# A change to a kernel

A Trainium2 kernel in raw Bass. Each change is traced through the code before it is run; then its result is given, and at the end why.

## The inputs

From the reference program:

~~~python
kernel_name = 'mk_adaln_ffn_d2_seqx_r8_23f270'
~~~

The reference program's inputs, by name, type and shape:

~~~text
x: float32 [2, 512, 128]
cond_1024: float32 [2, 128]
mask_Bx1x1xS_ff0: float32 [2, 1, 1, 512]
L0_cond_c_attn_w: float32 [128, 384]
L0_cond_c_attn_b: float32 [384]
L0_cond_c_proj_w: float32 [128, 128]
L0_cond_c_proj_b: float32 [128]
L0_cond_uk_w: float32 [128, 128]
L0_cond_uk_b: float32 [128]
L0_cond_uv_w: float32 [128, 128]
L0_cond_uv_b: float32 [128]
L0_ffn_expert_tokens: float32 [8, 128]
L0_ffn_W1: float32 [8, 128, 512]
L0_ffn_b1: float32 [8, 512]
L0_ffn_W2: float32 [8, 512, 512]
L0_ffn_b2: float32 [8, 512]
L0_ffn_W3: float32 [8, 512, 128]
L0_ffn_b3: float32 [8, 128]
L1_cond_weight: float32 [1, 128, 128, 1]
L1_ffn_gate_w: float32 [128, 8]
L1_ffn_c_fc: float32 [8, 128, 512]
L1_ffn_fc_bias: float32 [8, 1, 512]
L1_ffn_c_proj: float32 [8, 512, 128]
L1_ffn_proj_bias: float32 [8, 1, 128]
~~~

## The kernel

This version passes the check below. Parts that the changes do not touch are left out, as marked.

~~~python
from contextlib import ExitStack
import concourse.bass as bass
from concourse import mybir
ALU = mybir.AluOpType
ACT = mybir.ActivationFunctionType
F32 = mybir.dt.float32
BF16 = mybir.dt.bfloat16
F16 = mybir.dt.float16
I32 = mybir.dt.int32
U32 = mybir.dt.uint32
AX_X = mybir.AxisListType.X
P = 128
B, S, D = 2, 512, 128
R = S // P
H, HD = 16, 8
G = 4
NG = H // G
KC = S // P
E = 8
HID = 512
HC = HID // P
# ... lines 22 to 31 left out
NB = (2 * B * S + E * (P - 1)) // P
# ... lines 33 to 37 left out
W_UP = 128.0
DOWN = 1.0 / (IN_UP * W_UP)
PRODUCTS = ((0, 0), (0, 1), (1, 0))
# ... lines 41 to 49 stand in the diff
    3 * E * HC + 6, 3 * E * HC + 6 + E)
N_ROWS = ROW_IMG + B
def score_units():
# ... lines 53 to 57 left out
UNITS = score_units()
# ... lines 59 to 62 left out
def build(nc, x, cond, mask, attn_w, attn_b, proj_w, proj_b, uk_w, uk_b, uv_w, uv_b,
          et, W1, b1, W2, b2, W3, b3, l1w, gate_w, c_fc, fc_b, c_proj, pr_b, out):
    ctx = ExitStack()
    with ctx:
# ... lines 67 to 72 left out
        x0_d = dram("x0_slots", (E * SLOTS0, 2 * D), F16)
        y0_d = dram("y0_slots", (NB * P, D), F32)
        x1_d = dram("x1_slots", (DUMP1 + P, D), F32)
# ... lines 76 to 83 stand in the diff
        a_sb = sb("a_sb", [P, B, R, D])
        a16_sb = sb("a16_sb", [P, B, R, 2, D], F16)
        ident = sb("ident", [P, P])
        identh = sb("identh", [P, P], F16)
        identb = sb("identb", [P, P], BF16)
        tri = sb("tri", [P, P], BF16)
# ... lines 90 to 99 left out
        bidx = sb("bidx", [1, NB, E])
# ... lines 101 to 128 left out
        with ExitStack() as at:
# ... lines 130 to 152 left out
            onT = sb("onT", [P, B, R, P], F32, at)
            aT = sb("aT", [P, B, R, P], F32, at)
            pimg = sb("pimg", [P, 2, S], F32, at)
            mrow = sb("mrow", [3 * G, 2, S], BF16, at)
            on_sb = sb("on_sb", [P, 2, H, HD], F32, at)
            mA = sb("mA", [P, B, KC, H], F32, at)
            qa = sb("qa", [MAX_ROW, 2, G, S], BF16, at)
            ka = sb("ka", [MAX_ROW, 2, G, IMG + S], BF16, at)
            rows_sb = sb("rows_sb", [P, D], F32, at)
            proj_sb = sb("proj_sb", [P, D], F32, at)
            nrm = sb("nrm", [P, B, 8], F32, at)
            causal_a = sb("causal_a", [P, P], BF16, at)
            causal_b = sb("causal_b", [P, P], BF16, at)
            hmask = sb("hmask", [P, H], F32, at)
            v_sb = sb("v_sb", [P, B, KC, H, HD + 1], F32, at)
            vimg = sb("vimg", [P, B], F32, at)
            kimg_bd = sb("kimg_bd", [P, B, H], F32, at)
            vimg_bd = sb("vimg_bd", [P, B, H, 32], F32, at)
            simg = sb("simg", [P, B, KC, H], F32, at)
            negm = sb("negm", [P, KC, G], F32, at)
            mr = sb("mr", [P, KC, G], F32, at)
            mp = sb("mp", [P, KC, 3, G], BF16, at)
            rden = sb("rden", [P, H], F32, at)
        w3_sb = [[sb(f"w3_sb{k}{q}", [P, E * P], F16) for q in range(2)] for k in range(HC)]
        b3_sb = sb("b3_sb", [P, E * D])
        fc_sb = sb("fc_sb", [P, E, HID])
        cp_sb = sb("cp_sb", [P, E, HC, D])
        prb_sb = sb("prb_sb", [P, E, D])
        back = sb("back", [P, B, R, 2, D])
        xcT = sb("xcT", [P, B, R, P])
        with ExitStack() as f0:
# ... lines 184 to 189 stand in the diff
        tg = sb("tg", [P, 2, CT, D])
        tgT = sb("tgT", [P, 2, CAP])
        hT = sb("hT", [P, 2, HC, CAP])
        z_sb = sb("z_sb", [P, 2, CT, D])
        def sems(names):
            return [sem(n) for n in names.split()]
        (x_in, rows_in, wqkv_in, uk_in, cond_in, mask_in, misc_in, b3_in, w_up, w_hi, w_lo, w3_lo, l1w_in,
         zero_out, const_out) = sems(
# ... lines 198 to 204 stand in the diff
            "xT_done xT_ready cols_done cols_ready img_done img_ready qkv_done qkv_ready hi_ready "
            "mid_ready parts_ready v_done v_ready simg_done simg_ready vimg_done vimg_ready "
            "var_ready sqrt_ready wc_ready wcT_done wcT_ready mask_ready kbd_ready vplace_ready")
        rows_out = [sem(f"rows_out{n}") for n in range(2 * B)]
        krest_out = [sem(f"krest_out{b}") for b in range(B)]
        a_done, a_used, m_parts, s_done, exp_done, pv_done, o_ready, cnt_ready, slot_ready, tab_ready, row0_ready = sems(
            "a_done a_used m_parts s_done exp_done pv_done o_ready cnt_ready slot_ready tab_ready row0_ready")
        qka_in = [sem(f"qka_in{n}") for n in range(2)]
        qkb_in = [sem(f"qkb_in{n}") for n in range(2)]
        sent0, tx_done, xgT_ready, mm1_done, gelu1_done, h1_ready, mm2_done, gelu2_done, h2_ready, \
# ... lines 215 to 221 stand in the diff
        x1_ready, xc_done, xc_ready, lg_done, lg_ready, cnt1_ready, rank1_done, slot1_ready, dl_ready, \
            th_ready, sent1 = sems(
                "x1_ready xc_done xc_ready lg_done lg_ready cnt1_ready rank1_done slot1_ready dl_ready "
                "th_ready sent1")
        tt_done, tgT_ready, fc_done, hT_ready, z_done, z_ready, r_ready, out_sent = sems(
# ... lines 227 to 232 left out
            def step(ins):
                nonlocal steps
                steps += 1
                ins.then_inc(stepped, 1)
                eng.wait_ge(stepped, steps)
# ... lines 238 to 246 left out
        def chunk_units(kc):
            return [k + 1 for k, u in enumerate(UNITS) if u[0] == kc]
        def b_pieces():
            out = [[] for _ in range(groups + 1)]
            for c in range(groups * KC + 1):
                n, kc = divmod(c, KC)
# ... lines 253 to 263 left out
        def merged(one, two):
            at = sorted([((i + 0.5) / len(one), 0, p) for i, p in enumerate(one)]
                        + [((i + 0.5) / len(two), 1, p) for i, p in enumerate(two)], key=lambda q: q[:2])
            return [p for _, _, p in at]
        by_group = b_pieces()
        schedule = []
        for n in range(groups + LAG):
            first = a_pieces(n) if n < groups + 1 else []
            if n == groups - 1:
                first = first + tail(0)
            schedule += merged(first, by_group[n - LAG] if n >= LAG else [])
        schedule += tail(1) + [("total",)]
        a_order = [p for p in schedule if p[0] not in ("s", "pv")]
        a_at = {p: i for i, p in enumerate(a_order)}
        pair = [ctx.enter_context(nc.psum_tensor(f"pair{n}", [P, 2, 512], F32)) for n in range(2)]
        single = [ctx.enter_context(nc.psum_tensor(f"bank{n}", [P, 512], F32)) for n in range(4, 8)]
        def bank(n):
            return pair[n // 2][:, n % 2, :] if n < 4 else single[n - 4][:, :]
# ... lines 282 to 285 left out
        def p_index(n, k):
            return n * NU + k - 1
        def chunk_of(w):
# ... lines 289 to 295 stand in the diff
            _, values = nc.values_load_multi_w_load_instructions(
                tab[0:1, row, bass.ds(first, n)], engines=[eng], min_val=0,
# ... lines 298 to 313 stand in the diff
        @block.sync
        def _(sp):
            sp.dma_start(x_sb[:, :, :, :], x.rearrange("b (p r) d -> p b r d", r=R)).then_inc(x_in, 16)
            for at_row, n, src in (
                    (ROW_B1, E * HC, b1.rearrange("e (c p) -> (e c) p", p=P)),
                    (ROW_B2, E * HC, b2.rearrange("e (c p) -> (e c) p", p=P)),
                    (ROW_FC, E * HC, fc_b.rearrange("e o (c p) -> (e o c) p", p=P)),
# ... lines 321 to 327 left out
            def store_parts(b):
                for i in range(2):
# ... lines 330 to 333 left out
                    for c, m in enumerate(which):
                        sp.dma_start(rows[c * HD:(c + 1) * HD].rearrange("d h t -> h d t"),
                                     part[:, n, m, 0:width]).then_inc(rows_out[n], 16)
            sp.wait_ge(consts, 1)
# ... lines 338 to 354 left out
            def load_a(n):
# ... lines 356 to 358 left out
                sp.dma_start(qa[:, n % 2], q_rows_d[b][:, g * G:(g + 1) * G, :]).then_inc(qka_in[n % 2], 16)
                sp.dma_start(ka[:, n % 2], k_rows_d[b][0:MAX_ROW, g * G:(g + 1) * G, :]
                             ).then_inc(qka_in[n % 2], 16)
# ... lines 362 to 385 left out
            def load_block(j, c, first):
                i, s, _ = block_of(j, c)
                if later(i, 2):
                    sp.wait_ge(tx_done, i - 1)
                sp.dma_start(xg[:, s].rearrange("p q d -> p (q d)"), x0_d[bass.ds(first, P), :]
                             ).then_inc(xg_in[s], 16)
            def store_block(j, c):
                i, s, _ = block_of(j, c)
                sp.wait_ge(y_ready, i + 1)
                sp.dma_start(y0_d[bass.ds(i * P, P), :], y_sb[:, s, :]).then_inc(y_out[s], 16)
# ... lines 396 to 398 left out
            first = table(mybir.EngineType.SP, 1, 0, LEAD + 4)
            for i in range(4):
                load_block(0, i, first[i])
# ... lines 402 to 410 stand in the diff
            for i in range(REST, NB):
                if i + 4 < NB:
                    load_block(0, i + 4, first[i - REST])
# ... lines 414 to 437 left out
                sp.wait_ge(r_ready, R * (b + 1))
                sp.dma_start(out[b].rearrange("(p r) d -> p r d", r=R), x_sb[:, b]).then_inc(out_sent, 16)
            sp.wait_ge(out_sent, 16 * B)
# ... lines 441 to 454 stand in the diff
                               base=0, pattern=[[-1, P]], channel_multiplier=1)
            pool.affine_select(out=causal_a[:, :], in_=causal_a[:, :], compare_op=ALU.is_ge, fill=MASKED,
                               base=0, pattern=[[-1, P]], channel_multiplier=1)
            pool.affine_select(out=causal_b[:, :], in_=causal_b[:, :], compare_op=ALU.is_ge, fill=MASKED,
                               base=0, pattern=[[1, P]], channel_multiplier=-1)
            pool.affine_select(out=tri[:, :], in_=tri[:, :], compare_op=ALU.is_ge, fill=0.0, base=-1,
                               pattern=[[1, P]], channel_multiplier=-1)
            pool.memset(mrowone[:, :, 1:IMG], 0.0)
            step(pool.affine_select(out=hmask[:, :], in_=hmask[:, :], compare_op=ALU.is_ge, fill=0.0,
                                    base=0, pattern=[[-HD, H]], channel_multiplier=1))
            step(pool.affine_select(out=hmask[:, :], in_=hmask[:, :], compare_op=ALU.is_ge, fill=0.0,
                                    base=HD - 1, pattern=[[HD, H]], channel_multiplier=-1))
            pool.tensor_copy(hsel[:, :, 0], hmask[:, :])
            pool.affine_select(out=place[:, :, 0:HD], in_=place[:, :, 0:HD], compare_op=ALU.not_equal,
                               fill=1.0, base=0, pattern=[[-HD, H], [-1, HD]], channel_multiplier=1)
            at_one = onec[:, :, HD].rearrange("p (g j) -> p g j", j=G)
            pool.affine_select(out=at_one, in_=at_one, compare_op=ALU.not_equal, fill=1.0, base=0,
                               pattern=[[0, NG], [-32, G]], channel_multiplier=1)
            any_f = {"allow_small_or_imprecise_dtypes": True}
            pool.iota(iota_e[:, :, :], [[0, R], [1, E]], base=0, channel_multiplier=0, **any_f)
            pool.iota(base0[:, :], [[SLOTS0, E]], base=0, channel_multiplier=0, **any_f)
            pool.iota(base1[:, :], [[CAP, E]], base=0, channel_multiplier=0, **any_f)
            pool.iota(tcut[:, :, :], [[0, E], [P, SLOTS0 // P]], base=0, channel_multiplier=0, **any_f)
# ... lines 478 to 483 stand in the diff
            x1_clear = x1_d[0:DUMP1].rearrange("(p w) d -> p (w d)", p=P)
            half = DUMP1 // P * D // 2
# ... lines 486 to 489 left out
            def load_weights(n):
                if n >= W_RING:
                    pool.wait_ge(w_lo, n - W_RING + 1)
                pool.dma_start(w_ring[n % W_RING][:, :, :], w_tile(n)[0].rearrange("e p n -> p e n")
                               ).then_inc(w_in[n % W_RING], 16)
# ... lines 495 to 502 stand in the diff
                load_weights(n)
            for n in range(W_EARLY):
# ... lines 505 to 507 left out
            def dispatch(b, rows, slots, dst, signal):
                for r in range(R):
                    for k in range(2):
                        pool.indirect_dma_start(
                            dst, bass.IndirectOffsetOnAxis(ap=slots[:, k, b, r:r + 1], axis=0),
# ... lines 513 to 525 left out
            def collect(slots, src, signals):
                for b in range(B):
                    for r in range(R):
                        for k in range(2):
                            pool.indirect_dma_start(
                                back[:, b, r, k, :], None, src,
                                bass.IndirectOffsetOnAxis(ap=slots[:, k, b, r:r + 1], axis=0)
                            ).then_inc(signals[b * R + r], 16)
            for s in range(2):
                pool.wait_ge(y_out[s], 16 * ((NB - s + 1) // 2))
# ... lines 536 to 544 left out
        def _(act):
# ... lines 546 to 558 left out
            for n in range(2 * B):
                b, i = divmod(n, 2)
                w = IMG + S if i else S
                src = k32[:, b, :] if i else q32[:, b, :]
                act.wait_ge(qkv_ready, n + 1)
                act.copy(part[:, n, 0, 0:w], src).then_inc(hi_ready, 1)
                act.wait_ge(mid_ready, n + 1)
# ... lines 566 to 575 stand in the diff
                if piece[0] != "s":
                    continue
                _, n, k = piece
# ... lines 579 to 590 left out
                kc, heads, _ = UNITS[k - 1]
                width = heads * (S - kc * P)
                act.activation(p_ring[:, w % P_RING, 0:width], bank(4 + v % 3)[:, 0:width], ACT.Exp
                               ).then_inc(exp_done, 1)
            act.wait_ge(pv_done, groups * KC)
# ... lines 596 to 603 stand in the diff
                                         bias=cols[:, bass.ds(e * HC + (bias_row + c), 1)], scale=DOWN)
                ins.then_inc(done, 1)
            def gelu1(j, c, e):
                i, s, _ = block_of(j, c)
                act.wait_ge(mm1_done, i + 1)
                if later(i, 1):
                    act.wait_ge(h1_ready, i)
# ... lines 611 to 636 stand in the diff
            for e in range(E):
                for c in range(HC):
                    act.wait_ge(fc_done, e * HC + c + 1)
                    if e >= 2 and c == 0:
                        act.wait_ge(z_done, e - 1)
                    act.activation(hT[:, e % 2, c, :], bank(2 + c % 2)[:, 0:CAP], ACT.Gelu,
                                   bias=cols[:, ROW_FC + e * HC + c:ROW_FC + e * HC + c + 1]
                                   ).then_inc(hT_ready, 1)
# ... lines 645 to 651 stand in the diff
                    ins = tr(bank(b)[:, r * P:(r + 1) * P], x_sb[:, b, r, :], ident[:, :])
                ins.then_inc(xT_done, 1)
            pe.wait_ge(rows_in, 16 * 9)
            pe.wait_ge(uk_in, 32)
            tr(bank(2)[:, 0:N_ROWS], rows_sb[0:N_ROWS, :], ident[0:N_ROWS, 0:N_ROWS])
            tr(bank(2)[:, P:2 * P], uk_sb, ident[:, :])
            tr(bank(2)[:, 2 * P:3 * P], uv_sb, ident[:, :]).then_inc(cols_done, 1)
            pe.wait_ge(xT_ready, 1)
            pe.wait_ge(wqkv_in, 16)
            mm(bank(4), wqkv[:, 0:D], xT[:, 0, :], start=True, stop=True).then_inc(qkv_done, 1)
            mm(bank(5), wqkv[:, D:2 * D], xT[:, 0, :], start=True, stop=True).then_inc(qkv_done, 1)
            pe.wait_ge(cols_ready, 1)
            mm(bank(3)[:, 0:B], ukT, cols[:, ROW_IMG:ROW_IMG + B], start=True, stop=True)
            mm(bank(3)[:, B:2 * B], uvT, cols[:, ROW_IMG:ROW_IMG + B], start=True, stop=True
               ).then_inc(img_done, 1)
            pe.wait_ge(xT_ready, 2)
            mm(bank(6), wqkv[:, 0:D], xT[:, 1, :], start=True, stop=True).then_inc(qkv_done, 1)
            mm(bank(7), wqkv[:, D:2 * D], xT[:, 1, :], start=True, stop=True).then_inc(qkv_done, 1)
            for b in range(B):
                for kc in range(KC):
# ... lines 672 to 677 stand in the diff
                    ins = mm(bank(3)[:, g * P:(g + 1) * P],
                             hsel[:, g * G:(g + 1) * G, :].rearrange("p h c -> p (h c)"),
                             vplace[:, g * G:(g + 1) * G, :].rearrange("p h c -> p (h c)"),
# ... lines 681 to 683 left out
            for b in range(B):
                pe.wait_ge(qkv_ready, 2 * b + 1)
                for t in range(KC):
                    at_c = (b * KC + t) * H
                    ins = mm(bank(2)[:, at_c:at_c + H], q32[:, b, t * P:(t + 1) * P], kimg_bd[:, b, :],
# ... lines 689 to 692 left out
            for b in range(B):
                ins = tr(bank(3)[:, b * P:(b + 1) * P], wc_sb[:, b, :], ident[:, :])
# ... lines 695 to 699 left out
            def score(n, t, hp):
                b, g = divmod(n, NG)
                pe.wait_ge(qka_in[n % 2], 32 * (n // 2 + 1))
                n_keys = (t + 1) * P
                for i in range(2):
                    j = 2 * hp + i
                    to = a_bank(("score", n, t, hp))[:, i, :]
                    mm(to[:, 0:n_keys], qa[:, n % 2, j, t * P:(t + 1) * P],
# ... lines 708 to 730 left out
            def values(n, kc):
# ... lines 732 to 739 left out
                for k in chunk_units(kc):
                    _, heads, j0 = UNITS[k - 1]
# ... lines 742 to 748 left out
            for piece in schedule:
# ... lines 750 to 786 left out
                elif kind == "route":
                    b, = arg
                    pe.wait_ge(a_used, a_at[("aT", b)] + 1)
                    for r in range(R):
                        ins = mm(to[:, r * E:(r + 1) * E], aT[:, b, r, :], cols[:, ROW_ET:ROW_ET + E],
                                 start=True, stop=True)
                elif kind == "count":
                    b, = arg
                    pe.wait_ge(cnt_ready, b + 1)
                    ins = mm(to[:, 0:E], tri[:, :], cntb[:, 0, b, :], start=True, stop=(b == 0))
                    for b_ in range(b):
                        ins = mm(to[:, 0:E], onesb[:, :], cntb[:, 0, b_, :], start=False, stop=(b_ == b - 1))
                else:
                    for b in range(B):
                        ins = mm(to[:, 0:E], onesb[:, :], cntb[:, 0, b, :], start=(b == 0), stop=(b == B - 1))
                ins.then_inc(a_done, 1)
            def transpose_x(j, c):
                i, s, turn = block_of(j, c)
                pe.wait_ge(xg_in[s], 16 * (turn + 1))
                if later(i, 1):
                    pe.wait_ge(xgT_ready, i)
                to = bank(0).bitcast(F16)
                for q in range(2):
                    ins = tr(to[:, q * P:(q + 1) * P], xg[:, s, q, :], identh[:, :])
                ins.then_inc(tx_done, 1)
            def first_layer(j, c, e):
                i, s, _ = block_of(j, c)
                pe.wait_ge(xgT_ready, i + 1)
                if later(i, 2):
                    pe.wait_ge(gelu1_done, i - 1)
                for m in range(HC):
                    for n, (wq, xq) in enumerate(PRODUCTS):
                        ins = mm(bank(1 + s)[:, m * P:(m + 1) * P], w1_sb[m][wq][:, bass.ds(e * P, P)],
                                 xgT[:, s, xq, :], start=(n == 0), stop=(n == len(PRODUCTS) - 1))
                ins.then_inc(mm1_done, 1)
# ... lines 822 to 836 stand in the diff
                if later(i, 1):
                    pe.wait_ge(y_ready, i)
                for k in range(HC):
                    for n, (wq, hq) in enumerate(PRODUCTS):
                        ins = mm(bank(5)[:, 0:D], h2[:, s, hq, k * P:(k + 1) * P],
                                 w3_sb[k][wq][:, bass.ds(e * P, P)], start=(k == 0 and n == 0),
                                 stop=(k == HC - 1 and n == len(PRODUCTS) - 1))
                ins.then_inc(mm3_done, 1)
# ... lines 845 to 876 stand in the diff
                b, r = divmod(q, R)
                pe.wait_ge(x1_ready, q + 1)
                if q >= 2:
                    pe.wait_ge(xc_ready, q - 1)
                mm(bank(q % 2)[:, 0:D], wcT_sb[:, b, :], x_sb[:, b, r, :], start=True, stop=True)
                mm(bank(q % 2)[:, D:2 * D], x_sb[:, b, r, :], wcT_sb[:, b, :], start=True, stop=True
                   ).then_inc(xc_done, 1)
                if q:
                    pe.wait_ge(xc_ready, q)
                    ins = mm(bank(2)[:, (q - 1) * E:q * E], xcT[:, (q - 1) // R, (q - 1) % R, :],
                             gate_sb[:, :], start=True, stop=True)
            pe.wait_ge(xc_ready, B * R)
            mm(bank(2)[:, (B * R - 1) * E:B * R * E], xcT[:, B - 1, R - 1, :], gate_sb[:, :], start=True,
# ... lines 890 to 892 left out
            for n in range(2 * B):
                to = bank(3)[:, n * E:(n + 1) * E]
                ins = mm(to, tri[:, :], c1[:, n, :], start=True, stop=(n == 0))
                for before in range(n):
                    ins = mm(to, onesb[:, :], c1[:, before, :], start=False, stop=(before == n - 1))
            ins.then_inc(rank1_done, 1)
            def transpose_t(e):
# ... lines 900 to 902 left out
                for c in range(CT):
                    k = P if c < CT - 1 else LAST
                    ins = tr(bank(e % 2)[:, c * P:c * P + k], tg[0:k, e % 2, c, :], ident[0:k, 0:k])
# ... lines 906 to 914 left out
            def project(e):
                pe.wait_ge(hT_ready, (e + 1) * HC)
# ... lines 917 to 935 left out
        def _(dve):
            step = stepper(dve, dve_step)
            tt, ts, copy = dve.tensor_tensor, dve.tensor_scalar, dve.tensor_copy
            dve.memset(zeros, 0.0).then_inc(zeroed, 1)
# ... lines 940 to 952 left out
            tt(mpart[:, 2, :], mres[:, :], mpart[:, 1, :], ALU.subtract).then_inc(mask_ready, 1)
# ... lines 954 to 958 left out
            copy(cols[:, :], bank(2)[:, 0:N_ROWS])
            copy(ukT, bank(2)[:, P:2 * P])
            copy(uvT, bank(2)[:, 2 * P:3 * P]).then_inc(cols_ready, 1)
            dve.wait_ge(cols_ready, 1)
            def qkv(n):
                b, i = divmod(n, 2)
                dve.wait_ge(qkv_done, n + 1)
                if i == 0:
                    ts(q32[:, b, :], bank(4 + n), cols[:, ROW_QKV:ROW_QKV + 1], SM_SCALE, ALU.add, ALU.mult
# ... lines 968 to 971 left out
            def residue(n):
                b, i = divmod(n, 2)
# ... lines 974 to 976 left out
                tt(res[:, i, 0:w], src, part[:, n, 0, 0:w], ALU.subtract).then_inc(mid_ready, 1)
            def last_part(n):
                b, i = divmod(n, 2)
                w = IMG + S if i else S
                dve.wait_ge(act_step, n + 1)
                tt(part[:, n, 2, 0:w], res[:, i, 0:w], part[:, n, 1, 0:w], ALU.subtract
# ... lines 983 to 985 left out
            dve.memset(k32[:, :, 0:IMG], 0.0)
            step(ts(vimg[:, :], bank(3)[:, B:2 * B], cols[:, ROW_UV:ROW_UV + 1], None, ALU.add))
# ... lines 988 to 997 stand in the diff
            qkv(2)
            last_part(1)
# ... lines 1000 to 1008 left out
            ts(vplace, place, vimg[:, 1:2], None, ALU.mult).then_inc(vplace_ready, 1)
# ... lines 1010 to 1012 left out
            step(tt(nrm[:, :, 4], nrm[:, :, 3], nrm[:, :, 3], ALU.mult))
            step(tt(nrm[:, :, 5], nrm[:, :, 4], nrm[:, :, 1], ALU.mult))
            step(ts(nrm[:, :, 6], nrm[:, :, 5], -0.5, 1.5, ALU.mult, ALU.add))
            step(tt(nrm[:, :, 7], nrm[:, :, 6], nrm[:, :, 3], ALU.mult))
            last_part(2)
            residue(3)
            for b in range(B):
                ins = ts(wc_sb[:, b, :], wc_sb[:, b, :], nrm[:, b, 7:8], None, ALU.mult)
# ... lines 1021 to 1026 left out
            copy(simg[:, :, :, :].rearrange("p b t h -> p (b t h)"), bank(2)[:, 0:B * KC * H]
                 ).then_inc(simg_ready, 1)
            dve.wait_ge(wcT_done, 1)
            copy(wcT_sb[:, :, :].rearrange("p b i -> p (b i)"), bank(3)[:, 0:B * P]).then_inc(wcT_ready, 1)
            dve.wait_ge(simg_ready, 1)
            def maxima(n):
# ... lines 1033 to 1042 left out
                tt(mp[:, :, 2, :], mr[:, :, :], mp[:, :, 1, :], ALU.subtract).then_inc(m_parts, 1)
# ... lines 1044 to 1055 left out
            for piece in schedule:
# ... lines 1057 to 1059 left out
                if kind == "pv":
                    n, kc = arg
                    if kc == KC - 1:
# ... lines 1063 to 1065 left out
                        copy(o_sb[:, n % O_RING, :], bank(7)).then_inc(o_ready, 1)
# ... lines 1067 to 1077 left out
                elif kind == "maxT":
# ... lines 1079 to 1081 left out
                    copy(mrow[:, n % 2, :], flat.bitcast(BF16)[0:3 * G, 0:S]).then_inc(a_used, 1)
# ... lines 1083 to 1090 left out
                elif kind == "onT":
                    b, r = arg
                    copy(onT[:, b, r, :], flat[:, 0:P]).then_inc(a_used, 1)
# ... lines 1094 to 1107 left out
                elif kind == "route":
                    b, = arg
                    copy(lg[:, b].rearrange("p r e -> p (r e)"), flat[:, 0:R * E]).then_inc(a_used, 1)
# ... lines 1111 to 1115 left out
                    copy(cntb[:, 0, b, :], cnt[:, 0, b, :]).then_inc(cnt_ready, 1)
                elif kind == "count":
# ... lines 1118 to 1126 left out
                    copy(slot0[:, :, b, :], slot_f[:, :, b, :]).then_inc(slot_ready, 1)
                else:
# ... lines 1129 to 1138 left out
                    step(tt(endblk[:, :, :], ended[:, :, :],
                            nblk[0:1, :].rearrange("p (o e) -> p o e", o=1).broadcast_to(wide), ALU.mult))
                    dve.tensor_reduce(tabf[:, 0, :], ended[:, :, :], AX_X, ALU.add)
                    step(dve.tensor_reduce(tabf[:, 1, :], endblk[:, :, :], AX_X, ALU.add))
                    step(tt(tabf[:, 2, :], bidx[:, :, 0], tabf[:, 1, :], ALU.subtract))
                    step(ts(tabf[:, 3, :], tabf[:, 2, :], float(P), None, ALU.mult))
                    step(dve.scalar_tensor_tensor(out=tabf[:, 4, :], in0=tabf[:, 0, :], scalar=float(SLOTS0),
                                                  in1=tabf[:, 3, :], op0=ALU.mult, op1=ALU.add))
# ... lines 1147 to 1149 left out
                    step(tt(shift[:, :], cumb[:, :], nblk[:, :], ALU.subtract))
                    step(dve.scalar_tensor_tensor(out=shift[:, :], in0=shift[:, :], scalar=float(P),
                                                  in1=base0[:, :], op0=ALU.mult, op1=ALU.subtract))
                    for k in range(2):
                        for b in range(B):
                            ins = tt(pick[:, k, b], oh[:, k, b],
                                     shift[:, :].rearrange("p (o e) -> p o e", o=1).broadcast_to([P, R, E]),
                                     ALU.mult)
# ... lines 1158 to 1164 left out
            def copy_x(j, c):
                i, s, _ = block_of(j, c)
                dve.wait_ge(tx_done, i + 1)
                if later(i, 2):
# ... lines 1169 to 1174 stand in the diff
                if later(i, 2):
                    dve.wait_ge(mm2_done, i - 1)
                ts(h1[:, s, 0, :], h32[:, 0], IN_UP, None, ALU.mult).then_inc(hi1_ready, 1)
                dve.wait_ge(hi1_ready, i + 1)
                dve.scalar_tensor_tensor(out=h1[:, s, 1, :], in0=h32[:, 0], scalar=IN_UP, in1=h1[:, s, 0, :],
                                         op0=ALU.mult, op1=ALU.subtract).then_inc(h1_ready, 1)
            def split_2(j, c):
                i, s, _ = block_of(j, c)
                dve.wait_ge(gelu2_done, i + 1)
                if later(i, 2):
                    dve.wait_ge(mm3_done, i - 1)
                ts(h2[:, s, 0, :], h32[:, 1], IN_UP, None, ALU.mult).then_inc(hi2_ready, 1)
                dve.wait_ge(hi2_ready, i + 1)
                dve.scalar_tensor_tensor(out=h2[:, s, 1, :], in0=h32[:, 1], scalar=IN_UP, in1=h2[:, s, 0, :],
                                         op0=ALU.mult, op1=ALU.subtract).then_inc(h2_ready, 1)
            def result(j, c, e):
                i, s, turn = block_of(j, c)
                dve.wait_ge(mm3_done, i + 1)
                if later(i, 2):
                    dve.wait_ge(y_out[s], 16 * turn)
                dve.scalar_tensor_tensor(out=y_sb[:, s, :], in0=bank(5)[:, 0:D], scalar=DOWN,
                                         in1=b3_sb[:, bass.ds(e * D, D)], op0=ALU.mult, op1=ALU.add
                                         ).then_inc(y_ready, 1)
# ... lines 1198 to 1205 stand in the diff
            of = table(mybir.EngineType.DVE, 0, 0, LEAD)
# ... lines 1207 to 1231 stand in the diff
            for q in range(B * R):
                b, r = divmod(q, R)
                dve.wait_ge(back_in[q], 32)
                step(tt(back[:, b, r, 0, :], back[:, b, r, 0, :], back[:, b, r, 1, :], ALU.add))
                dve.scalar_tensor_tensor(out=x_sb[:, b, r, :], in0=back[:, b, r, 0, :], scalar=0.5,
                                         in1=x_sb[:, b, r, :], op0=ALU.mult, op1=ALU.add
                                         ).then_inc(x1_ready, 1)
                if q:
                    give_xc = divmod(q - 1, R)
                    dve.wait_ge(xc_done, q)
                    copy(a_sb[:, give_xc[0], give_xc[1], :], bank((q - 1) % 2)[:, 0:D])
                    copy(xcT[:, give_xc[0], give_xc[1], :], bank((q - 1) % 2)[:, D:2 * D]
                         ).then_inc(xc_ready, 1)
            dve.wait_ge(xc_done, B * R)
            copy(a_sb[:, B - 1, R - 1, :], bank((B * R - 1) % 2)[:, 0:D])
            copy(xcT[:, B - 1, R - 1, :], bank((B * R - 1) % 2)[:, D:2 * D]).then_inc(xc_ready, 1)
            dve.wait_ge(lg_done, 1)
            step(copy(lg[:, :, :, :].rearrange("p b r e -> p (b r e)"), bank(2)[:, 0:B * R * E]))
# ... lines 1250 to 1253 left out
            copy(cntb[:, :, :, :], cnt[:, :, :, :]).then_inc(cnt1_ready, 1)
            tt(dl[:, :, :], top_v[:, :, :, 0], top_v[:, :, :, 1], ALU.subtract).then_inc(dl_ready, 1)
# ... lines 1256 to 1258 left out
            step(copy(by_kb[:, :, 0, :], bank(3)[:, 0:2 * B * E].rearrange("p (q e) -> p q e", e=E)))
# ... lines 1260 to 1278 left out
            def copy_t(e):
                dve.wait_ge(tt_done, e + 1)
                if e >= 2:
                    dve.wait_ge(fc_done, (e - 1) * HC)
                copy(tgT[:, e % 2, :], bank(e % 2)[:, 0:CAP]).then_inc(tgT_ready, 1)
# ... lines 1284 to 1299 left out
            for q in range(B * R):
# ... lines 1301 to 1305 left out
                dve.scalar_tensor_tensor(out=x_sb[:, b, r, :], in0=back[:, b, r, 1, :],
                                         scalar=p_sb[:, 1, b, r:r + 1], in1=x_sb[:, b, r, :],
                                         op0=ALU.mult, op1=ALU.add).then_inc(r_ready, 1)
# ... lines 1309 to 1331 left out
~~~

## The check

Each version is built for the chip and then run in the instruction-level simulator with its race detector on. The run must end, and the outputs must be finite and agree with the reference within bounds. A version can fail by a data race, a semaphore race, a deadlock, NaN or inf, wrong values, a read of memory that it has not written, or a refusal by the build. The simulator fills memory that was never written with NaN and refuses most reads of bytes that still belong to an earlier tile.

## Change 1, to the kernel above

~~~diff
--- before.py
+++ after.py
@@ -41,9 +41,9 @@
 W_TILES = HC * HC + 2 * HC
 W_EARLY = HC * HC + HC
 W_RING = 4
-LEAD = 3
-PAIRS = (NB - LEAD - 4) // 2
-REST = LEAD + 2 * PAIRS
+LEAD, UNROLL = 3, 4
+LOOPS = (NB - LEAD - 4) // UNROLL
+REST = LEAD + LOOPS * UNROLL
 DUMP1 = E * CAP
 ROW_B1, ROW_B2, ROW_FC, ROW_QKV, ROW_PROJ, ROW_UK, ROW_UV, ROW_ET, ROW_IMG = (
     0, E * HC, 2 * E * HC, 3 * E * HC, 3 * E * HC + 3, 3 * E * HC + 4, 3 * E * HC + 5,
@@ -76,8 +76,7 @@
         y1_d = dram("y1_slots", (DUMP1 + P, D), F32)
         def sb(name, shape, dt=F32, stack=ctx):
             return stack.enter_context(nc.sbuf_tensor(name, shape, dt))
-        w2_sb = [[[sb(f"w2_sb{k}{m}{q}", [P, E * P], F16) for q in range(2)] for m in range(HC)]
-                 for k in range(HC)]
+        w2_sb = [[sb(f"w2_sb{k}{q}", [P, E * HID], F16) for q in range(2)] for k in range(HC)]
         w1_sb = [[sb(f"w1_sb{m}{q}", [P, E * P], F16) for q in range(2)] for m in range(HC)]
         w_ring = [sb(f"w_ring{n}", [P, E, P]) for n in range(W_RING)]
         x_sb = sb("x_sb", [P, B, R, D])
@@ -184,6 +183,7 @@
             xg = sb("xg", [P, 2, 2, D], F16, f0)
             xgT = sb("xgT", [P, 2, 2, P], F16, f0)
             h32 = sb("h32", [P, 2, HID], F32, f0)
+            z32 = sb("z32", [P, HID], F32, f0)
             h1 = sb("h1", [P, 2, 2, HID], F16, f0)
             h2 = sb("h2", [P, 2, 2, HID], F16, f0)
             y_sb = sb("y_sb", [P, 2, D], F32, f0)
@@ -198,7 +198,8 @@
             "x_in rows_in wqkv_in uk_in cond_in mask_in misc_in b3_in w_up w_hi w_lo w3_lo l1w_in "
             "zero_out const_out")
         w_in = [sem(f"w_in{n}") for n in range(W_RING)]
-        pool_step, dve_step, act_step, consts, zeroed = sems("pool_step dve_step act_step consts zeroed")
+        pool_step, dve_step, act_step, ident_ready, consts, zeroed = sems(
+            "pool_step dve_step act_step ident_ready consts zeroed")
         (xT_done, xT_ready, cols_done, cols_ready, img_done, img_ready, qkv_done, qkv_ready, hi_ready,
          mid_ready, parts_ready, v_done, v_ready, simg_done, simg_ready, vimg_done, vimg_ready,
          var_ready, sqrt_ready, wc_ready, wcT_done, wcT_ready, mask_ready, kbd_ready, vplace_ready) = sems(
@@ -215,7 +216,7 @@
             mm3_done, y_ready = sems(
                 "sent0 tx_done xgT_ready mm1_done gelu1_done h1_ready mm2_done gelu2_done h2_ready "
                 "mm3_done y_ready")
-        hi1_ready, hi2_ready = sems("hi1_ready hi2_ready")
+        hi1_ready, hi2_ready, z_copied, tz_done = sems("hi1_ready hi2_ready z_copied tz_done")
         xg_in = [sem(f"xg_in{n}") for n in range(2)]
         y_out = [sem(f"y_out{n}") for n in range(2)]
         back_in = [sem(f"back_in{n}") for n in range(B * R)]
@@ -289,7 +290,7 @@
             n, k = divmod(w, NU)
             return n * KC + UNITS[k][0]
         def block_of(j, c):
-            return 2 * j + c, c % 2, j + c // 2
+            return UNROLL * j + c, c % 2, UNROLL // 2 * j + c // 2
         def later(count, least):
             return not isinstance(count, int) or count >= least
         def table(eng, row, first, n):
@@ -298,16 +299,16 @@
                 max_val=(E - 1) if row == 0 else E * SLOTS0 - P,
                 skip_runtime_bounds_check_because="the table's values are clamped when it is made")
             return values
-        w2_tiles = [(k, m) for k in range(HC) for m in range(HC)]
         def w_tile(n):
             cols_of = lambda c: slice(c * P, (c + 1) * P)
+            by_expert = lambda t, at: t[:, :].rearrange("p (e n) -> p e n", e=E)[:, :, at]
             if n < HC * HC:
-                k, m = w2_tiles[n]
-                return W2[:, cols_of(k), cols_of(m)], w2_sb[k][m]
+                k, m = divmod(n, HC)
+                return W2[:, cols_of(k), cols_of(m)], [by_expert(t, cols_of(m)) for t in w2_sb[k]]
+            k = (n - HC * HC) % HC
             if n < HC * HC + HC:
-                return W1[:, :, cols_of(n - HC * HC)], w1_sb[n - HC * HC]
-            k = n - HC * HC - HC
-            return W3[:, cols_of(k), :], w3_sb[k]
+                return W1[:, :, cols_of(k)], [by_expert(t, cols_of(0)) for t in w1_sb[k]]
+            return W3[:, cols_of(k), :], [by_expert(t, cols_of(0)) for t in w3_sb[k]]
         width = ZERO_COLS // D
         n_clear = E * SLOTS0 // P // width + 4
         block = ctx.enter_context(nc.Block())
@@ -402,9 +403,9 @@
             for i in range(LEAD):
                 load_block(0, i + 4, first[i + 4])
                 store_block(0, i)
-            with sp.Fori(0, PAIRS) as j:
-                first = table(mybir.EngineType.SP, 1, 2 * j + (LEAD + 4), 2)
-                for n in range(2):
+            with sp.Fori(0, LOOPS) as j:
+                first = table(mybir.EngineType.SP, 1, UNROLL * j + (LEAD + 4), UNROLL)
+                for n in range(UNROLL):
                     load_block(j, LEAD + n + 4, first[n])
                     store_block(j, LEAD + n)
             first = table(mybir.EngineType.SP, 1, REST + 4, NB - REST - 4) if REST + 4 < NB else ()
@@ -441,14 +442,15 @@
         @block.gpsimd
         def _(pool):
             step = stepper(pool, pool_step)
-            for t, v in ((ident, 0.0), (identb, 0.0), (identh, 0.0), (causal_a, 0.0), (causal_b, 0.0), (tri, 1.0),
+            step(pool.memset(ident[:, :], 0.0))
+            pool.affine_select(out=ident[:, :], in_=ident[:, :], compare_op=ALU.not_equal, fill=1.0, base=0,
+                               pattern=[[-1, P]], channel_multiplier=1).then_inc(ident_ready, 1)
+            for t, v in ((identb, 0.0), (identh, 0.0), (causal_a, 0.0), (causal_b, 0.0), (tri, 1.0),
                          (onesb, 1.0), (hmask, 1.0)):
                 last = pool.memset(t[:, :], v)
             pool.memset(mrowzero[:, :, :], 0.0)
             pool.memset(mrowone[:, :, :], 1.0)
             step(pool.memset(early[:, 0:3], 0.0))
-            pool.affine_select(out=ident[:, :], in_=ident[:, :], compare_op=ALU.not_equal, fill=1.0, base=0,
-                               pattern=[[-1, P]], channel_multiplier=1)
             pool.affine_select(out=identb[:, :], in_=identb[:, :], compare_op=ALU.not_equal, fill=1.0,
                                base=0, pattern=[[-1, P]], channel_multiplier=1)
             pool.affine_select(out=identh[:, :], in_=identh[:, :], compare_op=ALU.not_equal, fill=1.0,
@@ -478,6 +480,7 @@
             pool.iota(bidx[:, :, :], [[1, NB], [0, E]], base=0, channel_multiplier=0, **any_f)
             pool.iota(dump[:, :], [[0, 1]], base=DUMP1, channel_multiplier=1, **any_f).then_inc(consts, 1)
             pool.wait_ge(zeroed, 1)
+            pool.wait_ge(qka_in[1], 32)
             x0_clear = x0_d.rearrange("(n p w) d -> n p (w d)", p=P, w=width)
             for n in range(E * SLOTS0 // P // width):
                 pool.dma_start(x0_clear[n], zeros.bitcast(F16)).then_inc(zero_out, 16)
@@ -495,8 +498,8 @@
             def low_part(n):
                 pool.wait_ge(w_hi, n + 1)
                 _, (hi, lo) = w_tile(n)
-                pool.tensor_tensor(lo[:, :], w_ring[n % W_RING][:, :, :].rearrange("p e n -> p (e n)"),
-                                   hi[:, :], ALU.subtract).then_inc(w_lo, 1)
+                pool.tensor_tensor(lo, w_ring[n % W_RING][:, :, :],
+                                   hi, ALU.subtract).then_inc(w_lo, 1)
                 if n + W_RING < W_TILES:
                     load_weights(n + W_RING)
             for n in range(W_RING):
@@ -566,10 +569,10 @@
                 act.copy(part[:, n, 1, 0:w], res[:, i, 0:w]).then_inc(act_step, 1)
             def high_part(n):
                 act.wait_ge(w_in[n % W_RING], 16 * (n // W_RING + 1))
-                tile = w_ring[n % W_RING][:, :, :].rearrange("p e n -> p (e n)")
+                tile = w_ring[n % W_RING][:, :, :]
                 act.activation(tile, tile, ACT.Copy, scale=W_UP).then_inc(w_up, 1)
                 act.wait_ge(w_up, n + 1)
-                act.copy(w_tile(n)[1][0][:, :], tile).then_inc(w_hi, 1)
+                act.copy(w_tile(n)[1][0], tile).then_inc(w_hi, 1)
             act.wait_ge(zero_out, 16 * n_clear)
             act.wait_ge(parts_ready, 2 * B)
             for piece in schedule:
@@ -596,8 +599,8 @@
             act.wait_ge(a_done, a_at[("on", B - 1, R - 1)] + 1)
             for n in range(W_EARLY, W_TILES):
                 act.wait_ge(w_in[n % W_RING], 16 * (n // W_RING + 1))
-                tile = w_ring[n % W_RING][:, :, :].rearrange("p e n -> p (e n)")
-                act.activation(w_tile(n)[1][0][:, :], tile, ACT.Copy, scale=W_UP).then_inc(w_hi, 1)
+                tile = w_ring[n % W_RING][:, :, :]
+                act.activation(w_tile(n)[1][0], tile, ACT.Copy, scale=W_UP).then_inc(w_hi, 1)
             def hidden_units(i, e, got, to, bias_row, done):
                 for c in range(HC):
                     ins = act.activation(to[:, c * P:(c + 1) * P], got[:, c * P:(c + 1) * P], ACT.Gelu,
@@ -611,26 +614,27 @@
                 hidden_units(i, e, bank(1 + s), h32[:, 0], ROW_B1, gelu1_done)
             def gelu2(j, c, e):
                 i, s, _ = block_of(j, c)
-                act.wait_ge(mm2_done, i + 1)
+                act.wait_ge(tz_done, i + 1)
                 if later(i, 1):
                     act.wait_ge(h2_ready, i)
-                hidden_units(i, e, bank(3 + s), h32[:, 1], ROW_B2, gelu2_done)
+                hidden_units(i, e, bank(4), h32[:, 1], ROW_B2, gelu2_done)
             act.wait_ge(tab_ready, 1)
             act.wait_ge(a_used, len(a_order))
-            of = table(mybir.EngineType.Activation, 0, 0, LEAD + 1)
+            of = table(mybir.EngineType.Activation, 0, 0, LEAD + 2)
             gelu1(0, 0, of[0])
+            gelu1(0, 1, of[1])
             for i in range(LEAD):
-                gelu1(0, i + 1, of[i + 1])
+                gelu1(0, i + 2, of[i + 2])
                 gelu2(0, i, of[i])
-            with act.Fori(0, PAIRS) as j:
-                of = table(mybir.EngineType.Activation, 0, 2 * j + LEAD, 3)
-                for n in range(2):
-                    gelu1(j, LEAD + n + 1, of[n + 1])
+            with act.Fori(0, LOOPS) as j:
+                of = table(mybir.EngineType.Activation, 0, UNROLL * j + LEAD, UNROLL + 2)
+                for n in range(UNROLL):
+                    gelu1(j, LEAD + n + 2, of[n + 2])
                     gelu2(j, LEAD + n, of[n])
             of = table(mybir.EngineType.Activation, 0, REST, NB - REST)
             for i in range(REST, NB):
-                if i + 1 < NB:
-                    gelu1(0, i + 1, of[i + 1 - REST])
+                if i + 2 < NB:
+                    gelu1(0, i + 2, of[i + 2 - REST])
                 gelu2(0, i, of[i - REST])
             act.wait_ge(dl_ready, 1)
             act.activation(th[:, :, :], dl[:, :, :], ACT.Tanh, scale=0.5).then_inc(th_ready, 1)
@@ -645,7 +649,7 @@
         @block.tensor
         def _(pe):
             mm, tr = pe.matmul, pe.transpose
-            pe.wait_ge(consts, 1)
+            pe.wait_ge(ident_ready, 1)
             pe.wait_ge(x_in, 16)
             for b in range(B):
                 for r in range(R):
@@ -672,6 +676,7 @@
                     ins = mm(bank(b)[:, kc * P:(kc + 1) * P], xT[:, b, kc * P:(kc + 1) * P],
                              wqkv[:, 2 * D:3 * D], start=True, stop=True)
                 ins.then_inc(v_done, 1)
+            pe.wait_ge(consts, 1)
             for b in range(B):
                 pe.wait_ge(vplace_ready, b + 1)
                 for g in range(NG):
@@ -822,15 +827,21 @@
             def second_layer(j, c, e):
                 i, s, _ = block_of(j, c)
                 pe.wait_ge(h1_ready, i + 1)
-                if later(i, 2):
-                    pe.wait_ge(gelu2_done, i - 1)
+                if later(i, 1):
+                    pe.wait_ge(z_copied, i)
+                for k in range(HC):
+                    for n, (wq, hq) in enumerate(PRODUCTS):
+                        ins = mm(bank(3), h1[:, s, hq, k * P:(k + 1) * P], w2_sb[k][wq][:, bass.ds(e * HID, HID)],
+                                 start=(k == 0 and n == 0), stop=(k == HC - 1 and n == len(PRODUCTS) - 1))
+                ins.then_inc(mm2_done, 1)
+            def transpose_z(j, c):
+                i, _, _ = block_of(j, c)
+                pe.wait_ge(z_copied, i + 1)
+                if later(i, 1):
+                    pe.wait_ge(gelu2_done, i)
                 for m in range(HC):
-                    for k in range(HC):
-                        for n, (wq, hq) in enumerate(PRODUCTS):
-                            ins = mm(bank(3 + s)[:, m * P:(m + 1) * P], w2_sb[k][m][wq][:, bass.ds(e * P, P)],
-                                     h1[:, s, hq, k * P:(k + 1) * P], start=(k == 0 and n == 0),
-                                     stop=(k == HC - 1 and n == len(PRODUCTS) - 1))
-                ins.then_inc(mm2_done, 1)
+                    ins = tr(bank(4)[:, m * P:(m + 1) * P], z32[:, m * P:(m + 1) * P], ident[:, :])
+                ins.then_inc(tz_done, 1)
             def third_layer(j, c, e):
                 i, s, _ = block_of(j, c)
                 pe.wait_ge(h2_ready, i + 1)
@@ -845,32 +856,37 @@
             pe.wait_ge(tab_ready, 1)
             pe.wait_ge(a_used, len(a_order))
             pe.wait_ge(w_lo, W_EARLY)
-            of = table(mybir.EngineType.PE, 0, 0, LEAD + 1)
+            of = table(mybir.EngineType.PE, 0, 0, LEAD + 2)
             transpose_x(0, 0)
             transpose_x(0, 1)
             first_layer(0, 0, of[0])
+            transpose_x(0, 2)
+            first_layer(0, 1, of[1])
             for i in range(LEAD):
-                transpose_x(0, i + 2)
-                first_layer(0, i + 1, of[i + 1])
                 second_layer(0, i, of[i])
+                first_layer(0, i + 2, of[i + 2])
+                transpose_x(0, i + 3)
+                transpose_z(0, i)
                 if i == 0:
                     pe.wait_ge(w3_lo, HC)
                 if i:
                     third_layer(0, i - 1, of[i - 1])
-            with pe.Fori(0, PAIRS) as j:
-                of = table(mybir.EngineType.PE, 0, 2 * j + (LEAD - 1), 4)
-                for n in range(2):
-                    transpose_x(j, LEAD + n + 2)
-                    first_layer(j, LEAD + n + 1, of[n + 2])
+            with pe.Fori(0, LOOPS) as j:
+                of = table(mybir.EngineType.PE, 0, UNROLL * j + (LEAD - 1), UNROLL + 3)
+                for n in range(UNROLL):
                     second_layer(j, LEAD + n, of[n + 1])
+                    first_layer(j, LEAD + n + 2, of[n + 3])
+                    transpose_x(j, LEAD + n + 3)
+                    transpose_z(j, LEAD + n)
                     third_layer(j, LEAD + n - 1, of[n])
             of = table(mybir.EngineType.PE, 0, REST - 1, NB - REST + 1)
             for i in range(REST, NB):
+                second_layer(0, i, of[i + 1 - REST])
                 if i + 2 < NB:
-                    transpose_x(0, i + 2)
-                if i + 1 < NB:
-                    first_layer(0, i + 1, of[i + 2 - REST])
-                second_layer(0, i, of[i + 1 - REST])
+                    first_layer(0, i + 2, of[i + 3 - REST])
+                if i + 3 < NB:
+                    transpose_x(0, i + 3)
+                transpose_z(0, i)
                 third_layer(0, i - 1, of[i - REST])
             third_layer(0, NB - 1, of[NB - REST])
             for q in range(B * R):
@@ -988,10 +1004,10 @@
             step(ts(k32[:, :, 0], bank(3)[:, 0:B], cols[:, ROW_UK:ROW_UK + 1], None, ALU.add))
             qkv(1)
             residue(0)
+            dve.wait_ge(consts, 1)
             for b in range(B):
                 ins = ts(kimg_bd[:, b, :], hmask[:, :], k32[:, b, 0:1], None, ALU.mult)
             ins.then_inc(kbd_ready, 1)
-            dve.wait_ge(consts, 1)
             last_part(0)
             residue(1)
             ts(vplace, place, vimg[:, 0:1], None, ALU.mult).then_inc(vplace_ready, 1)
@@ -1169,6 +1185,12 @@
                     dve.wait_ge(mm1_done, i - 1)
                 copy(xgT[:, s].rearrange("p q n -> p (q n)"), bank(0).bitcast(F16)[:, 0:2 * P]
                      ).then_inc(xgT_ready, 1)
+            def copy_z(j, c):
+                i, _, _ = block_of(j, c)
+                dve.wait_ge(mm2_done, i + 1)
+                if later(i, 1):
+                    dve.wait_ge(tz_done, i)
+                copy(z32[:, :], bank(3)).then_inc(z_copied, 1)
             def split_1(j, c):
                 i, s, _ = block_of(j, c)
                 dve.wait_ge(gelu1_done, i + 1)
@@ -1198,8 +1220,7 @@
             for n in range(W_EARLY, W_TILES):
                 dve.wait_ge(w_hi, n + 1)
                 _, (hi, lo) = w_tile(n)
-                dve.scalar_tensor_tensor(out=lo[:, :], in0=w_ring[n % W_RING][:, :, :].rearrange(
-                    "p e n -> p (e n)"), scalar=W_UP, in1=hi[:, :], op0=ALU.mult, op1=ALU.subtract
+                dve.scalar_tensor_tensor(out=lo, in0=w_ring[n % W_RING][:, :, :], scalar=W_UP, in1=hi, op0=ALU.mult, op1=ALU.subtract
                     ).then_inc(w3_lo, 1)
             dve.wait_ge(tab_ready, 1)
             dve.wait_ge(b3_in, 16)
@@ -1207,25 +1228,30 @@
             copy_x(0, 0)
             copy_x(0, 1)
             split_1(0, 0)
+            copy_x(0, 2)
+            split_1(0, 1)
             for i in range(LEAD):
-                copy_x(0, i + 2)
-                split_1(0, i + 1)
+                copy_z(0, i)
+                copy_x(0, i + 3)
+                split_1(0, i + 2)
                 if i:
                     result(0, i - 1, of[i - 1])
                 split_2(0, i)
-            with dve.Fori(0, PAIRS) as j:
-                of = table(mybir.EngineType.DVE, 0, 2 * j + (LEAD - 1), 2)
-                for n in range(2):
-                    copy_x(j, LEAD + n + 2)
-                    split_1(j, LEAD + n + 1)
+            with dve.Fori(0, LOOPS) as j:
+                of = table(mybir.EngineType.DVE, 0, UNROLL * j + (LEAD - 1), UNROLL)
+                for n in range(UNROLL):
+                    copy_z(j, LEAD + n)
+                    copy_x(j, LEAD + n + 3)
+                    split_1(j, LEAD + n + 2)
                     result(j, LEAD + n - 1, of[n])
                     split_2(j, LEAD + n)
             of = table(mybir.EngineType.DVE, 0, REST - 1, NB - REST + 1)
             for i in range(REST, NB):
+                copy_z(0, i)
+                if i + 3 < NB:
+                    copy_x(0, i + 3)
                 if i + 2 < NB:
-                    copy_x(0, i + 2)
-                if i + 1 < NB:
-                    split_1(0, i + 1)
+                    split_1(0, i + 2)
                 result(0, i - 1, of[i - REST])
                 split_2(0, i)
             result(0, NB - 1, of[NB - REST])
~~~

### Trace

1. The diff, hunk by hunk.
- Constants: `LEAD, UNROLL = 3, 4`, `LOOPS`, `REST`.
- `w2_sb`: 8 tiles [P, 4096] F16 replace 32 tiles [P, 1024]. `z32` [P, 512] F32 is added in `f0`.
- Semaphores `ident_ready`, `z_copied`, `tz_done` are added.
- `block_of` uses `UNROLL`. `w_tile` returns 3-D views, and the ACT, Pool and DVE weight splits use them.
- The SP, ACT, PE and DVE block loops are unrolled by 4, those of ACT, PE and DVE with a new order.
- Pool makes `ident` first, and waits `qka_in[1]` before the clears.
- PE waits `ident_ready` at the top and `consts` later. DVE waits `consts` earlier.
- The second layer now writes token-major into bank 3, then `copy_z`, then `transpose_z` into bank 4. `gelu2` reads bank 4.

2. Counts. `NB` = (2048 + 1016)//128 = 23. `LOOPS` = 16//4 = 4 and `REST` = 19, the same as before. `block_of(j, c)` gives i = 4j+c, s = c%2 (4j is even), turn = 2j + c//2 = i//2. For j=3, c=9: i=21, s=1, turn=10. Correct.

3. Table windows.
- SP: first 4j+7, 4 values, the last is 22.
- PE: base 4j+2, 7 values, last 14..20. `second` is block 4j+3+n at index n+1, `first` 4j+5+n at n+3, `third` 4j+2+n at n. The PE tail has base 18 and 5 values; `first_layer(0, 22)` at i=20 takes of[4], and the last `third` takes of[4] = 22.
- ACT: base 4j+3, 6 values, last 20; its tail base 19 takes of[3] for block 22.
- DVE: base 4j+2 and `result` at n.
- Lead: PE and ACT read up to of[4] of 5.
- `transpose_x` coverage: 0, 1, 2, then 3..5 in the lead, 6..21 in the loop, 22 at i=19. Each block occurs once.

4. Weight layout. For n=6, k=1 and m=2: the source is W2[:, 128:256, 256:384] in `w_ring` as [P, E, P]. The destination is `w2_sb[1][q]` viewed p e n with n=512, columns 256:384. The matmul reads `bass.ds(e * HID, HID)`, so expert e's four chunks are contiguous. For W1 and W3 the view has n=128 and `cols_of(0)` covers it all; k=(n-16)%4 gives 0..3 for n=16..19 and again for 20..23. All views are [P, 8, 128] on both sides of each copy and subtract. Partitions come from dim 0, so the operands are legal.

5. Second layer arithmetic. The stationary operand `h1[:, s, hq, k*P:(k+1)*P]` is [hidden, token]; the moving operand is [hidden, 512]. The output is [token, 512] F32, 2048 bytes, exactly one bank, with a moving width of 512, the limit in the Trainium skill's TensorE page. Start is only at k=0, n=0 and stop at the last: one group in bank 3. The transpose puts chunk m as [unit, token] at columns m*P, which is what `hidden_units` reads with bias column `e * HC + (bias_row + c)` and scale `DOWN`. Both are fp32, with `ident` fp32. The values agree.

6. Hazards of the ring. Can bank 3 be overwritten before `copy_z`? `second_layer(i)` waits `z_copied` ≥ i. Can z32 be overwritten during transposes? `copy_z(i)` waits `tz_done` ≥ i. Bank 4: `transpose_z(i)` waits `gelu2_done` ≥ i. h1 slot: `split_1(i)` waits `mm2_done` ≥ i-1. xgT slot: `mm1_done` ≥ i-1. Banks 1 and 2: `gelu1_done` ≥ i-1. h32 halves: `h1_ready` ≥ i and `h2_ready` ≥ i. Banks 0, 1/2, 3, 4, 5 are distinct, so no two stages share one; within each bank the waits order PE and the engine that reads it.

7. Does the new order deadlock? First trips. PE: tx0, tx1, first0, tx2, first1, second0, first2, tx3, tz0. DVE: x0, x1, split1(0), x2, split1(1), z0, x3, split1(2), split2(0). ACT: g1(0), g1(1), g1(2), g2(0).
- tx2 needs `xgT_ready` 2, from x1. x2 needs `tx_done` 3 and `mm1_done` 1, both earlier on PE than their dependents.
- split1(1) needs g1(1), whose `h1_ready` ≥ 1 comes from split1(0).
- first2 needs `xgT_ready` 3 and `gelu1_done` 1. z0 needs `mm2_done` 1.
- x3 needs tx3, and tx3 needs load 3, which waits `tx_done` ≥ 2.
- split1(2) needs g1(2), after first2. tz0 needs z0. g2(0) needs tz0, and split2(0) needs g2(0).

8. A middle trip, i=8. PE: second8 (`h1_ready` 9 from DVE trip 6; `z_copied` 8 from trip 7), first10 (x10 in DVE trip 7), tx11, tz8, third7 (`h2_ready` 8 from split_2(7)). tx11 needs load 11. SP issues it after store 6, which needs result 6, done in DVE trip 7 after third6 in PE trip 7. DVE: z8, x11, split1(10), result7 (after third7), split2(8). third7 does not wait on anything later in DVE trip 8: its `y_ready` ≥ 7 is result 6. The order is acyclic.

9. Last trips, i=21 and 22: no new `first` or `tx`. second22 needs `h1_ready` 23, and split_1(22) is in DVE trip 20. tz22, g2(22), split2(22), third22, result22 follow. Counts end at 23 for every semaphore.

10. Constants on Pool. `step(pool.memset(ident...))` waits its own completion before the `affine_select` that increments `ident_ready`, so the cross-core warning in the GPSIMD page is met. PE uses before its later `consts` wait: transposes with `ident`, `wqkv`, `cols`, `ukT`, `uvT`, `xT`. `hsel` comes after the wait. DVE's `hmask` read now follows `dve.wait_ge(consts, 1)`, and that `ts` was the one use which formerly had only PE's wait behind it. Left-out DVE and ACT lines before that point cannot be examined.

11. `pool.wait_ge(qka_in[1], 32)`. `load_a(1)` gives 16 + 16, both required. Increments toward 64 come from `load_a(3)`, which reuses the slot that PE reads only after 32, so the value is unambiguous. Can `load_a(1)` need the clears? ACT's `zero_out` wait stands after its part copies, and `load_a(1)` concerns batch 0 parts. Pool's `consts` increment precedes the wait. SP lines 338 to 358 are left out; nothing printed ties them to a clear. The source `zeros` now lives longer; ACT still waits `16 * n_clear` before its exponentials, but its placement is left out.

12. Memory. w2 stays 64 KiB per partition; growth is 2 KiB in `f0`, and the full total cannot be formed. z32's last reader, tz22, precedes third22, y_ready, the store and the gathers, so later tiles over that space follow it. More table values are live per engine (7 on PE, as SP already held); the Trainium skill does not give a register limit.

13. Weighing. No printed line yields a fault. The residual risks are the left-out SP lines before `load_a(1)`, the placement of `zeros`, the space total and registers. The riskiest new access is the reuse of the single z32 and bank 3, closed by `dve.wait_ge(tz_done, i)` and `pe.wait_ge(z_copied, i)`. The forecast is a pass.

Verdict before the run: it passes the check (chance of passing: 84 in 100).

### Result

The version passed the check.

## Why change 1 passed

A near version failed with a data race:

~~~text
RaceCondition: Single-core race (core 0)
READ(hmask) without proper synchronization with prior op WRITE(hmask) which is Pool instruction #25, but this READ is only synchronized with Pool instructions through #7.
Prior Instruction I-441 :  PL TensorScalarAffineSelect wait:S[pool_step]>=3 out=[dt.float32@hmask_set:[[16, 128], [1, 16]]] in=[R[Pool_zero], dt.float32@hmask_set:[[16, 128], [1, 16]]] base=7 pattern=[[8, 16]] channel_multiplier=-1 compare_op=AluOpType.is_ge fill_value=nan  update:S[pool_step]++1
[cut]
~~~

From that version to this one:

~~~diff
--- before.py
+++ after.py
@@ -1005,8 +1005,8 @@
             qkv(1)
             residue(0)
+            dve.wait_ge(consts, 1)
             for b in range(B):
                 ins = ts(kimg_bd[:, b, :], hmask[:, :], k32[:, b, 0:1], None, ALU.mult)
             ins.then_inc(kbd_ready, 1)
-            dve.wait_ge(consts, 1)
             last_part(0)
             residue(1)
~~~

The delicate place is DVE's read of `hmask` in `kimg_bd`. Before the change, PE began with `pe.wait_ge(consts, 1)`, so DVE work that waited on PE results also inherited Pool's finished constants. DVE's own `consts` wait could therefore stand after the read. The change puts `pe.wait_ge(ident_ready, 1)` at the top of PE and moves PE's `consts` wait down to the `vplace` matmuls. That inherited order now covers only Pool's work up to `ident`.

The near version differs only in keeping `dve.wait_ge(consts, 1)` after the `kimg_bd` loop. Its message names the write as Pool instruction #25, with `base=7`, pattern `[[8, 16]]` and a wait for `pool_step` 3. That is the second `hmask` select, with `base=HD - 1` and `[[HD, H]]`. It says the read is synchronized only through #7, likely the `ident_ready` edge, which the message does not name.

In the passing version the wait stands before the loop. Pool increments `consts` on its last iota, after both `hmask` selects, each of which passes through `step`. The deciding rule comes from the message and the code: a read of bytes that another engine wrote, with no barrier between, needs a wait chain that reaches the last write of those bytes, and moving one engine's wait can cut another engine's chain.

The trace in hindsight. The forecast was right. Step 10 decided it: it saw that the `hmask` read had relied on PE's wait and quoted the moved DVE wait. Its "the one use" cannot be checked, since DVE and ACT lines are left out.

Step 9 is false in "Counts end at 23 for every semaphore". `xg_in` and `y_out` are kept per slot in steps of 16; slot 0 takes 12 blocks and ends at 192, slot 1 takes 11 and ends at 176.

Steps 11 and 12 left open the unseen SP lines, the space total and the registers. The pass settles these for the build and the simulator. It also shows no race on `zeros` there. No chip run is given.

To carry over. When an engine's early wait is weakened to a narrower semaphore, list the reads and overwrites on other engines that reached those writes only through that engine, and check that each is still ordered after them, by its own wait or through another engine.
